# A change to a kernel

A Trainium2 kernel in raw Bass. Each change is traced through the code before it is run; then its result is given, and at the end why.

## The inputs

From the reference program:

~~~python
kernel_name = 'mk_flamingo_gated_d1_seqx_r4_667d55'
~~~

The reference program's inputs, by name, type and shape:

~~~text
x: float32 [8, 112, 256]
ctx_1024: float32 [8, 375, 256]
g_xattn: float32 [1]
g_ffn: float32 [1]
L0_xattn_Wq: float32 [256, 256]
L0_xattn_bq: float32 [256]
L0_xattn_Wk: float32 [256, 256]
L0_xattn_bk: float32 [256]
L0_xattn_Wv: float32 [256, 256]
L0_xattn_bv: float32 [256]
L0_xattn_Wo: float32 [256, 256]
L0_xattn_bo: float32 [256]
L0_ffn_gate_w: float32 [256, 8]
L0_ffn_gate_b: float32 [8]
L0_ffn_sw1: float32 [1, 256, 512]
L0_ffn_sb1: float32 [1, 512]
L0_ffn_sw2: float32 [1, 256, 256]
L0_ffn_sb2: float32 [1, 256]
L0_ffn_rw1: float32 [8, 256, 512]
L0_ffn_rb1: float32 [8, 512]
L0_ffn_rw2: float32 [8, 256, 256]
L0_ffn_rb2: float32 [8, 256]
~~~

## The kernel

This version passes the check below. Parts that the changes do not touch are left out, as marked.

~~~python
# ... lines 1 to 6 stand in the diff
ACT = mybir.ActivationFunctionType
AX = mybir.AxisListType
B, S, D = 8, 112, 256
HEADS, HD = 16, 16
KC = D // 128
TOK = B * S
HALF = TOK // 2
G = 4
NG = HEADS // G
E = 9
ER = 8
F = 256
PIECES = 3
PW = 512
# ... lines 21 to 29 stand in the diff
        def sem(name):
            return ctx.enter_context(nc.semaphore(name))
        x_sb = sb("x_sb", [S, B, D])
        w_hi = sb("w_hi", [128, E * PIECES * PW], F32R)
        w_lo = sb("w_lo", [128, E * PIECES * PW], F32R)
        ident = sb("ident", [128, 128])
        ones_r = sb("ones_r", [128, 128], F32R)
        gate_cols = sb("gate_cols", [128, 2])
        tanh_gate = sb("tanh_gate", [128, 2])
# ... lines 39 to 68 left out
        early = att.enter_context(ExitStack())
        xhat = sb("xhat", [S, B, D], scope=early)
        early.close()
# ... lines 72 to 101 stand in the diff
        sc_ps = [grid(bank[n], S, G, S) for n in (0, 1)]
        pT_ps = [grid(bank[n], S, G, S) for n in (2, 3)]
        oT_ps = grid(bank[4], 128, KC, S)
# ... lines 105 to 113 stand in the diff
        s_ctx = [sem(f"ctx_in{n}") for n in range(2)]
        s_raw = [sem(f"raw_in{j}") for j in range(PIECES)]
# ... lines 116 to 122 stand in the diff
        s_q, s_qt = sem("q_projected"), sem("qT_ready")
        s_tg = sem("tanh_gate_ready")
        s_qn = sem("q_now_ready")
        s_vp = sem("v_pad_ready")
        s_kd = [sem(f"k_diag_in{g}") for g in range(NG)]
        s_sc, s_mk, s_sh, s_ex, s_sum = (
            sem("scores_ready"), sem("scores_masked"), sem("scores_shifted"),
            sem("probs_ready"), sem("sums_ready"))
        s_pt, s_pts, s_pv = sem("probs_transposed"), sem("pT_ready"), sem("pv_done")
        s_rs, s_re, s_rt, s_rts = (
            sem("rsum_ready"), sem("rexp_ready"), sem("rsum_transposed"), sem("rT_ready"))
# ... lines 134 to 147 stand in the diff
            return slice(HD * (h % 8), HD * (h % 8) + HD)
        @block.sync
        def _(sp):
# ... lines 151 to 153 left out
            sp.dma_start(bqk_sb[:, :, :], bqk).then_inc(s_small, 16)
            sp.dma_start(bvo_sb[:, :, :], bvo.partition_broadcast(S)).then_inc(s_small, 16)
# ... lines 156 to 173 left out
            with sp.Fori(0, B // 2 - 1) as p:
                for j in range(PIECES):
                    load_weights(2 * p + 1, j)
                for g in range(NG):
                    sp.wait_ge(s_sc, NG * (2 * p + 1) + g + 1)
                    load_keys(p + 1, g)
                    if g:
                        load_weights(2 * p + 2, g - 1)
            for e in (B - 1, B):
                for j in range(PIECES):
# ... lines 184 to 199 stand in the diff
            nc.gpsimd.memset(ident[:, :], 0.0).then_inc(s_const, 1)
            nc.gpsimd.memset(mask[:, :], 0.0).then_inc(s_const, 1)
            pool.wait_ge(s_const, 2)
            nc.gpsimd.affine_select(out=ident[:, :], in_=ident[:, :], compare_op=ALU.not_equal, fill=1.0,
                                    base=0, pattern=[[-1, 128]], channel_multiplier=1).then_inc(s_const, 1)
            nc.gpsimd.affine_select(out=mask[:, :], in_=mask[:, :], compare_op=ALU.is_ge, fill=NEG,
                                    base=0, pattern=[[-1, S]], channel_multiplier=1).then_inc(s_const, 1)
            nc.gpsimd.memset(k_diag[:, :, :, :, :], 0.0).then_inc(s_zero, 1)
            nc.gpsimd.memset(v_pad[:, :, :, :, :], 0.0).then_inc(s_const, 1)
            nc.gpsimd.memset(ones_r[:, :].bitcast(F32), 1.0).then_inc(s_const, 1)
            def split(e, j):
                    at = bass.ds(PW * (PIECES * e + j), PW)
                    pool.wait_ge(s_whi, PIECES * e + j + 1)
                    nc.gpsimd.tensor_tensor(w_lo[:, at], raw[:, j, :], w_hi[:, at], ALU.subtract)\
                        .then_inc(s_wlo, 1)
            def shift(b, g):
                pool.wait_ge(s_mk, NG * b + g + 1)
# ... lines 217 to 222 stand in the diff
                    if g:
                        split(b, g - 1)
            for j in range(PIECES):
# ... lines 226 to 237 stand in the diff
                for k in range(KC):
                    last = nc.tensor.matmul(ps[:, 0:HALF], w[:, k, m * 128:(m + 1) * 128],
# ... lines 240 to 346 left out
            for n in range(2):
                for b in range(4 * n, 4 * n + 4):
                    pe.wait_ge(s_xh, B + b + 1)
                    for k in range(KC):
                        mm = nc.tensor.transpose(bank[2 * n + k][:, (b % 4) * S:(b % 4 + 1) * S],
                                                 x2n[:, b, k * 128:(k + 1) * 128], ident[0:S, 0:S])
# ... lines 353 to 411 stand in the diff
            for n in range(2):
                act.dma_start(ctxT_sb[:, :, n * HALF:(n + 1) * HALF], ctxT[:, :, n * HALF:(n + 1) * HALF])\
# ... lines 414 to 416 left out
            for n in range(2):
                for m in range(KC):
                    t = 2 * n + m
                    act.wait_ge(s_k, t + 1)
                    nc.scalar.activation(kT[:, m, n * HALF:(n + 1) * HALF], bank[t][:, 0:HALF], ACT.Identity,
                                         bias=bqk_sb[:, 1, m:m + 1]).then_inc(s_kt, 1)
# ... lines 423 to 465 left out
            def attend(i, now=True, before=True, more=True, first=False, second=False):
# ... lines 467 to 480 left out
                    act.wait_ge(s_pv, NG * i)
                if now:
# ... lines 483 to 489 stand in the diff
            with act.Fori(2, B - 1) as i:
                attend(i)
            attend(B - 1, more=False)
            attend(B, now=False, more=False)
# ... lines 494 to 527 stand in the diff
                for b in range(B):
                    if times == 0:
                        if b % (B // 2) == 0:
                            dve.wait_ge(s_x[b // (B // 2)], 16)
                        nc.vector.bn_stats(stats[:, b, :], src[:, b, :]).then_inc(s_st, 1)
# ... lines 533 to 600 left out
            dve.wait_ge(s_const, 4)
            attend(0, before=False, last=False, first=True)
            attend(1, last=False, second=True)
            with dve.Fori(2, B) as i:
                attend(i)
# ... lines 606 to 623 stand in the diff
                ins.then_inc(s_chain, 1)
# ... lines 625 to 631 stand in the diff
            step(nc.vector.tensor_reduce(gsum[:, :], pg[:, :, :], AX.X, ALU.max))
            nc.vector.tensor_tensor(pg[:, :, :], pg[:, :, :], over_e(gsum[:, :]), ALU.subtract).then_inc(s_gexp, 1)
# ... lines 634 to 637 left out
            for n in range(2):
# ... lines 639 to 643 left out
                step(nc.vector.tensor_reduce(first[:, :], eq[:, :, :], AX.X, ALU.min))
                step(nc.vector.tensor_tensor(hot[:, n, :, :], eq[:, :, :], over_e(first[:, :]), ALU.is_equal))
# ... lines 646 to 689 stand in the diff
    import concourse.bacc as bacc
    from concourse.bass_utils import run_bass_kernel_spmd
# ... lines 692 to 698 left out
    ctx = a["ctx_1024"][:, :S, :].transpose(2, 0, 1).reshape(D, TOK)
    arrays = {
# ... lines 701 to 705 left out
        "bvo": np.stack([a["L0_xattn_bv"], a["L0_xattn_bo"]]),
        "gates": np.concatenate([a["g_xattn"], a["g_ffn"]]),
# ... lines 708 to 715 stand in the diff
    out = nc.dram_tensor("out", (B, S, D), F32, kind="ExternalOutput").ap()
    block_kernel(nc, *aps, out)
    r = run_bass_kernel_spmd(nc, [{f"in_{n}": v for n, v in arrays.items()}], core_ids=[0])
    return r.results[0]["out"]
~~~

## The check

Each version is built for the chip and then run in the instruction-level simulator with its race detector on. The run must end, and the outputs must be finite and agree with the reference within bounds. A version can fail by a data race, a semaphore race, a deadlock, NaN or inf, wrong values, a read of memory that it has not written, or a refusal by the build. The simulator fills memory that was never written with NaN and refuses most reads of bytes that still belong to an earlier tile.

## Change 1, to the kernel above

~~~diff
--- before.py
+++ after.py
@@ -1,6 +1,9 @@
 from contextlib import ExitStack
 import concourse.bass as bass
 from concourse import mybir
+BF16 = mybir.dt.bfloat16
+I32 = mybir.dt.int32
+U32 = mybir.dt.uint32
 F32 = mybir.dt.float32
 F32R = mybir.dt.float32r
 ALU = mybir.AluOpType
@@ -21,9 +24,12 @@
 EPS = 1e-5
 NEG = -1e30
 LEAST = -3e38
-BIAS_ROWS = E * 2 * F // 128
-BIAS2_ROWS = E * D // 128
-def block_kernel(nc, x, ctxT, wqT, wkT, wvT, woT, bqk, bvo, gates, gate_w, gate_b, w_all, b_all, out):
+PART = 128
+TOP = 2
+NT = TOP * TOK // PART + ER - 1
+NV = 4
+def block_kernel(nc, x, ctxT, wqT, wkT, wvT, woT, bqk, bvo, gates, gate_w, gate_b, w_all, b_routed,
+                 b1_shared, b2_shared, out):
     with ExitStack() as ctx:
         def sb(name, shape, dt=F32, scope=ctx):
             return scope.enter_context(nc.sbuf_tensor(name, shape, dt))
@@ -72,30 +78,87 @@
         probs = sb("probs", [S, NG, G, S], scope=att)
         att.close()
         x2n = sb("x2n", [S, B, D])
-        x2T = sb("x2T", [128, KC, TOK])
-        x2T_hi = sb("x2T_hi", [128, KC, TOK], F32R)
-        x2T_lo = sb("x2T_lo", [128, KC, TOK], F32R)
         gw_sb = sb("gw_sb", [128, KC, ER])
         gb_sb = sb("gb_sb", [S, ER])
-        b_rows = sb("b_rows", [BIAS_ROWS + BIAS2_ROWS, 128])
-        b_rows_hi = sb("b_rows_hi", [BIAS_ROWS + BIAS2_ROWS, 128], F32R)
-        b_rows_lo = sb("b_rows_lo", [BIAS_ROWS + BIAS2_ROWS, 128], F32R)
-        bias = sb("bias", [128, E * (2 * F + D)], F32R)
+        b1s = sb("b1s", [128, 2 * KC])
+        b1s_half = sb("b1s_half", [128, KC])
+        b2s = sb("b2s", [S, D])
+        bias = sb("bias", [128, 2 * F + D], F32R)
         pg = sb("pg", [S, B, ER])
         pg2 = sb("pg2", [S, B, ER])
-        top = sb("top", [S, 2, B])
+        top = sb("top", [S, TOP, B])
         gsum = sb("gsum", [S, B])
         eq = sb("eq", [S, B, ER])
         first = sb("first", [S, B])
-        hot = sb("hot", [S, 2, B, ER])
+        hot = sb("hot", [S, TOP, B, ER])
+        both = sb("both", [S, 2 * B, ER], BF16)
         iota8 = sb("iota8", [S, B, ER])
-        cw = sb("cw", [S, B, E])
-        acc = sb("acc", [S, B, D])
-        th = sb("th", [S, 2, F])
-        ug = sb("ug", [S, 2, F])
-        gg = sb("gg", [S, 2, F])
-        gT_hi = sb("gT_hi", [128, 2, 2, S], F32R)
-        gT_lo = sb("gT_lo", [128, 2, 2, S], F32R)
+        before = sb("before", [S, S], BF16)
+        ones_b = sb("ones_b", [S, 128], BF16)
+        iota_j = sb("iota_j", [128, ER, 7])
+        less = sb("less", [128, ER, ER])
+        iota_t = sb("iota_t", [128, NT, ER])
+        iota_tok = sb("iota_tok", [S, NT])
+        iota_p = sb("iota_p", [S, PART])
+        row8 = sb("row8", [128, 1])
+        dump = sb("dump", [128, 1])
+        cnt_gt = sb("cnt_gt", [128, ER, 7])
+        tiles = sb("tiles", [128, ER])
+        t_less = sb("t_less", [128, ER, ER])
+        tile0 = sb("tile0", [128, ER])
+        tile_e = sb("tile_e", [128, NT])
+        tile_ei = sb("tile_ei", [1, NT + 1], I32)
+        e_hot = sb("e_hot", [128, NT + 1], F32R)
+        slots = sb("slots", [S, B, ER])
+        slot = sb("slot", [S, TOP * B])
+        slot_ti = sb("slot_ti", [S, TOP * B], I32)
+        slot_t = sb("slot_t", [S, TOP * B])
+        slot_p = sb("slot_p", [S, TOP * B])
+        vals = sb("vals", [S, TOP * B, NV])
+        top_hi = sb("top_hi", [S, TOP * B], F32R)
+        slot_w = sb("slot_w", [128, NT + 1])
+        late = sb("late", [128, NT])
+        empty = sb("empty", [128, NT])
+        smap = sb("smap", [128, NV, NT])
+        tok_i = sb("tok_i", [128, NT + 1], U32)
+        row_i = sb("row_i", [128, NT + 1], U32)
+        match = ctx.enter_context(ExitStack())
+        eq_t = sb("eq_t", [S, TOP * B, NT], scope=match)
+        t_ge = sb("t_ge", [128, NT, ER], scope=match)
+        match.close()
+        xg = sb("xg", [128, 2, D])
+        sel = sb("sel", [128, 2, 1], F32R)
+        gT_hi = sb("gT_hi", [128, 2, 2, 128], F32R)
+        gT_lo = sb("gT_lo", [128, 2, 2, 128], F32R)
+        ye = sb("ye", [128, 2, D])
+        split_b = ctx.enter_context(ExitStack())
+        b_raw = sb("b_raw", [ER, 2 * F + D], scope=split_b)
+        b_hi = sb("b_hi", [ER, 2 * F + D], F32R, scope=split_b)
+        b_lo = sb("b_lo", [ER, 2 * F + D], F32R, scope=split_b)
+        slot_e = sb("slot_e", [S, TOP, B, ER], scope=split_b)
+        split_b.close()
+        xT_hi = sb("xT_hi", [128, 2, KC, 128], F32R)
+        xT_lo = sb("xT_lo", [128, 2, KC, 128], F32R)
+        th = sb("th", [128, 2, F])
+        ug = sb("ug", [128, 2, F])
+        gg = sb("gg", [128, 2, F])
+        acc = x2n
+        route = ctx.enter_context(ExitStack())
+        x2T = sb("x2T", [128, KC, TOK], scope=route)
+        x2T_hi = sb("x2T_hi", [128, KC, TOK], F32R, scope=route)
+        x2T_lo = sb("x2T_lo", [128, KC, TOK], F32R, scope=route)
+        g_sh = x2T
+        gs_hi = sb("gs_hi", [128, KC, TOK], F32R, scope=route)
+        gs_lo = sb("gs_lo", [128, KC, TOK], F32R, scope=route)
+        a_sh = sb("a_sh", [128, HALF], scope=route)
+        u_sh = sb("u_sh", [128, HALF], scope=route)
+        b_sh = sb("b_sh", [128, HALF], scope=route)
+        slot_hot = sb("slot_hot", [S, TOP * B, PART], F32R, scope=route)
+        tile_val = sb("tile_val", [S, TOP * B, NV, NT], F32R, scope=route)
+        route.close()
+        y_back = sb("y_back", [S, TOP, B, D])
+        x_rows = nc.dram_tensor("x_rows", [TOK, D], F32, kind="Internal").ap()
+        y_rows = nc.dram_tensor("y_rows", [TOP * TOK + PART, D], F32, kind="Internal").ap()
         bank = [ctx.enter_context(nc.psum_tensor(f"bank{n}", [128, 512], F32)) for n in range(8)]
         def grid(t, p, n, w):
             return t[0:p, 0:n * w].rearrange("p (n w) -> p n w", n=n)
@@ -105,9 +168,13 @@
         rT_ps = grid(bank[5], 128, KC, S)
         y_ps = bank[6][0:S, 0:D]
         h_ps = [bank[n] for n in (0, 1)]
-        gT_ps = [grid(bank[n], 128, 2, S) for n in (2, 3)]
+        xt_ps = [grid(bank[n], 128, KC, 128) for n in (2, 3)]
+        gt_ps = [grid(bank[n], 128, 2, 128) for n in (6, 7)]
         ye_ps = [bank[n] for n in (4, 5)]
         lg_ps = grid(bank[6], S, B, ER)
+        pos_ps = grid(bank[4], S, B, ER)
+        cnt_ps = bank[5][:, 0:ER]
+        map_ps = grid(bank[7], 128, NV, NT)
         s_wk, s_wv, s_wq, s_small, s_b, s_wo = (
             sem(n) for n in ("wk_in", "wv_in", "wq_in", "small_in", "biases_in", "wo_in"))
         s_x = [sem(f"x_in{n}") for n in range(2)]
@@ -116,7 +183,7 @@
         s_const, s_zero = sem("consts_ready"), sem("zeros_ready")
         s_k, s_kt = sem("k_projected"), sem("kT_ready")
         s_v, s_vs = sem("v_projected"), sem("v_ready")
-        s_st2, s_x2hi = sem("meanvars_ready"), sem("x2T_hi_ready")
+        s_st2 = sem("meanvars_ready")
         s_st, s_stats, s_std, s_rstd, s_xh = (
             sem("stats_ready"), sem("meanvar_ready"), sem("std_ready"), sem("rstd_ready"), sem("xhat_ready"))
         s_xt, s_xts = sem("xhat_transposed"), sem("xhatT_ready")
@@ -134,14 +201,29 @@
         s_on, s_y, s_yb, s_x2 = sem("oT_ready"), sem("y_projected"), sem("y_biased"), sem("x2_ready")
         s_whi, s_wlo = sem("w_hi_ready"), sem("w_lo_ready")
         s_brow, s_bias = sem("bias_rows_split"), sem("bias_in")
+        s_fc = sem("expert_consts_ready")
+        s_x2hi, s_x2t32 = sem("x2T_hi_ready"), sem("x2T_ready")
+        s_xr, s_hot, s_pos, s_cnt = sem("x_rows_stored"), sem("hot_ready"), sem("pos_ready"), sem("counts_ready")
+        s_te, s_eh = sem("tile_experts_ready"), sem("e_hot_ready")
+        s_tv, s_map, s_idx = sem("tile_val_ready"), sem("map_ready"), sem("slot_rows_ready")
+        s_us, s_tha, s_aa, s_bb, s_pu = (
+            sem("shared_up"), sem("shared_tanh"), sem("shared_a"), sem("shared_b"), sem("shared_u"))
+        s_gs, s_gsh, s_gsl, s_ys, s_yse = (
+            sem("shared_g"), sem("shared_g_hi"), sem("shared_g_lo"), sem("shared_y"), sem("shared_y_out"))
+        s_xg = [sem(f"x_gathered{n}") for n in range(2)]
+        s_yw = [sem(f"y_scattered{n}") for n in range(2)]
+        s_xtp, s_xth, s_xtl, s_sel = (
+            sem("xg_transposed"), sem("xT_hi_ready"), sem("xT_lo_ready"), sem("sel_ready"))
+        s_xs, s_rsum = sem("shared_added"), sem("routed_summed")
+        s_yback = [sem(f"y_back_in{b}") for b in range(B)]
         s_gl = sem("gate_in")
         s_chain = sem("router_step")
-        s_x2t, s_x2ts, s_x2lo = sem("x2n_transposed"), sem("x2T_ready"), sem("x2T_lo_ready")
-        s_lg, s_cw = sem("logits_ready"), sem("weights_ready")
+        s_x2t, s_x2lo = sem("x2n_transposed"), sem("x2T_lo_ready")
+        s_lg = sem("logits_ready")
         s_gexp = sem("gate_exp_ready")
-        s_h, s_th, s_ug, s_gg, s_gt, s_gth, s_gtl, s_ye, s_acc = (
+        s_h, s_th, s_ug, s_gg, s_gt, s_gth, s_gtl, s_ye, s_yo = (
             sem("h_ready"), sem("tanh_ready"), sem("u_ready"), sem("g_ready"), sem("g_transposed"),
-            sem("gT_hi_ready"), sem("gT_lo_ready"), sem("ye_ready"), sem("acc_ready"))
+            sem("gT_hi_ready"), sem("gT_lo_ready"), sem("ye_ready"), sem("ye_weighted"))
         s_fin, s_out = sem("out_ready"), sem("out_stored")
         block = ctx.enter_context(nc.Block())
         def head_rows(h):
@@ -184,16 +266,29 @@
                     load_weights(e, j)
             sp.wait_ge(s_x2, B)
             sp.wait_ge(s_wlo, PIECES * E)
-            sp.dma_start(b_rows[:, :], b_all).then_inc(s_b, 16)
             sp.dma_start(gw_sb[:, :, :], gate_w).then_inc(s_gl, 16)
             sp.dma_start(gb_sb[:, :], gate_b.partition_broadcast(S)).then_inc(s_gl, 16)
+            sp.dma_start(b_raw[:, :], b_routed).then_inc(s_b, 16)
+            sp.dma_start(b1s[:, :], b1_shared).then_inc(s_b, 16)
+            sp.dma_start(b2s[:, :], b2_shared.partition_broadcast(S)).then_inc(s_b, 16)
+            for n in range(2):
+                half = slice(n * B // 2, (n + 1) * B // 2)
+                sp.wait_ge(s_xh, B + (n + 1) * B // 2)
+                sp.dma_start(x_rows.rearrange("(b s) d -> s b d", s=S)[:, half, :], x2n[:, half, :])\
+                    .then_inc(s_xr, 16)
             sp.wait_ge(s_brow, 2)
-            sp.wait_ge(s_zero, 2)
-            sp.dma_start(bias[0:1, :].bitcast(F32), b_rows_hi[:, :].bitcast(F32)).then_inc(s_bias, 16)
-            sp.dma_start(bias[1:2, :].bitcast(F32), b_rows_lo[:, :].bitcast(F32)).then_inc(s_bias, 16)
+            sp.wait_ge(s_fc, 1)
+            sp.dma_start(bias[0:ER, :].bitcast(F32), b_hi[:, :].bitcast(F32)).then_inc(s_bias, 16)
+            sp.dma_start(bias[ER:2 * ER, :].bitcast(F32), b_lo[:, :].bitcast(F32)).then_inc(s_bias, 16)
+            for n in range(2):
+                sp.wait_ge(s_yw[n], 16 * ((NT + 1 - n) // 2))
+            for b in range(B):
+                sp.dma_start(y_back[:, :, b, :],
+                             y_rows[0:TOP * TOK, :].rearrange("(k b s) d -> s k b d", k=TOP, s=S)[:, :, b, :])\
+                    .then_inc(s_yback[b], 16)
             for b in range(B):
                 sp.wait_ge(s_fin, b + 1)
-                sp.dma_start(out[b], x2n[:, b, :]).then_inc(s_out, 16)
+                sp.dma_start(out[b], acc[:, b, :]).then_inc(s_out, 16)
             sp.wait_ge(s_out, 16 * B)
         @block.gpsimd
         def _(pool):
@@ -217,6 +312,11 @@
                 nc.gpsimd.tensor_tensor(sc_sb[:, g % 2, :, :], sc_sb[:, g % 2, :, :],
                                         rowmax[:, g % 2, :].unsqueeze(2).to_broadcast([S, G, S]), ALU.subtract)\
                     .then_inc(s_sh, 1)
+            def shared_low(t):
+                m, at = t % 2, slice(t // 2 * HALF, (t // 2 + 1) * HALF)
+                pool.wait_ge(s_gsh, t + 1)
+                nc.gpsimd.tensor_tensor(gs_lo[:, m, at], g_sh[:, m, at], gs_hi[:, m, at], ALU.subtract)\
+                    .then_inc(s_gsl, 1)
             with pool.Fori(0, B) as b:
                 for g in range(NG):
                     shift(b, g)
@@ -226,12 +326,63 @@
                 split(E - 1, j)
             pool.wait_ge(s_wlo, PIECES * E)
             pool.wait_ge(s_x2, B)
-            nc.gpsimd.memset(bias[:, :].bitcast(F32), 0.0).then_inc(s_zero, 1)
-            nc.gpsimd.iota(iota8[:, :, :], pattern=[[0, B], [1, ER]], base=0, channel_multiplier=0,
-                           allow_small_or_imprecise_dtypes=True).then_inc(s_const, 1)
-            nc.gpsimd.memset(acc[:, :, :], 0.0).then_inc(s_const, 1)
-            nc.gpsimd.memset(cw[:, :, ER:E], 1.0).then_inc(s_const, 1)
-        N_CONST_ATT, N_CONST = 6, 9
+            nc.gpsimd.memset(bias[:, :].bitcast(F32), 0.0).then_inc(s_fc, 1)
+            small = dict(allow_small_or_imprecise_dtypes=True)
+            nc.gpsimd.iota(iota8[:, :, :], pattern=[[0, B], [1, ER]], base=0, channel_multiplier=0, **small)
+            nc.gpsimd.iota(iota_j[:, :, :], pattern=[[0, ER], [PART, 7]], base=0, channel_multiplier=0, **small)
+            nc.gpsimd.iota(iota_t[:, :, :], pattern=[[1, NT], [0, ER]], base=0, channel_multiplier=0, **small)
+            nc.gpsimd.iota(iota_tok[:, :], pattern=[[1, NT]], base=0, channel_multiplier=0, **small)
+            nc.gpsimd.iota(iota_p[:, :], pattern=[[1, PART]], base=0, channel_multiplier=0, **small)
+            nc.gpsimd.iota(row8[:, :], pattern=[[0, 1]], base=0, channel_multiplier=1, **small).then_inc(s_fc, 1)
+            nc.gpsimd.iota(dump[:, :], pattern=[[0, 1]], base=-TOP * TOK, channel_multiplier=-1, **small)
+            nc.gpsimd.iota(vals[:, :, 1], pattern=[[S, TOP * B]], base=0, channel_multiplier=1, **small)
+            nc.gpsimd.memset(vals[:, :, 0], 1.0)
+            nc.gpsimd.memset(ones_b[:, :], 1.0)
+            nc.gpsimd.memset(both[:, 0:B, :], 0.0)
+            nc.gpsimd.memset(before[:, :], 1.0)
+            nc.gpsimd.memset(less[:, :, :], 1.0).then_inc(s_fc, 1)
+            pool.wait_ge(s_fc, 3)
+            nc.gpsimd.affine_select(out=before[:, :], in_=before[:, :], compare_op=ALU.is_gt, fill=0.0,
+                                    base=0, pattern=[[1, S]], channel_multiplier=-1)
+            nc.gpsimd.affine_select(out=less[:, :, :], in_=less[:, :, :], compare_op=ALU.is_gt, fill=0.0,
+                                    base=0, pattern=[[1, ER], [-1, ER]], channel_multiplier=0).then_inc(s_fc, 1)
+            for n in range(2):
+                for k in range(KC):
+                    at = slice(n * HALF, (n + 1) * HALF)
+                    pool.wait_ge(s_x2t32, 2 * n + k + 1)
+                    pool.wait_ge(s_x2hi, 2 * n + k + 1)
+                    nc.gpsimd.tensor_tensor(x2T_lo[:, k, at], x2T[:, k, at], x2T_hi[:, k, at], ALU.subtract)\
+                        .then_inc(s_x2lo, 1)
+            for n in range(2):
+                for m in range(KC):
+                    t = 2 * n + m
+                    at = slice(n * HALF, (n + 1) * HALF)
+                    pool.wait_ge(s_aa, t + 1)
+                    nc.gpsimd.tensor_tensor(u_sh[:, :], u_sh[:, :], a_sh[:, :], ALU.mult).then_inc(s_pu, 1)
+                    pool.wait_ge(s_bb, t + 1)
+                    pool.wait_ge(s_pu, t + 1)
+                    nc.gpsimd.tensor_tensor(g_sh[:, m, at], u_sh[:, :], b_sh[:, :], ALU.mult).then_inc(s_gs, 1)
+                    if t:
+                        shared_low(t - 1)
+            shared_low(3)
+            def gather(t):
+                if t >= 2:
+                    pool.wait_ge(s_xtp, t - 1)
+                nc.gpsimd.indirect_dma_start(
+                    xg[:, t % 2, :], None, x_rows, bass.IndirectOffsetOnAxis(ap=tok_i[:, t:t + 1], axis=0),
+                    bounds_check=TOK - 1).then_inc(s_xg[t % 2], 16)
+            def scatter(t):
+                pool.wait_ge(s_yo, t + 1)
+                nc.gpsimd.indirect_dma_start(
+                    y_rows, bass.IndirectOffsetOnAxis(ap=row_i[:, t:t + 1], axis=0), ye[:, t % 2, :], None,
+                    bounds_check=TOP * TOK + PART - 1).then_inc(s_yw[t % 2], 16)
+            pool.wait_ge(s_idx, 1)
+            pool.wait_ge(s_xr, 32)
+            for t in range(NT + 4):
+                if t >= 4:
+                    scatter(t - 4)
+                if t < NT:
+                    gather(t)
         @block.tensor
         def _(pe):
             def project(ps, w, rhs, m, n):
@@ -353,59 +504,124 @@
                 mm.then_inc(s_x2t, 1)
             pe.wait_ge(s_gl, 32)
             for b in range(B):
-                pe.wait_ge(s_x2ts, KC * (b // 4 + 1))
+                pe.wait_ge(s_x2t32, KC * (b // 4 + 1))
                 for k in range(KC):
                     mm = nc.tensor.matmul(lg_ps[:, b, :], x2T[:, k, b * S:(b + 1) * S], gw_sb[:, k, :],
                                           start=(k == 0), stop=(k == KC - 1))
             mm.then_inc(s_lg, 1)
-            def split_product(ps, parts_hi, parts_lo, col, width, bias_at):
-                nc.tensor.matmul(ps, ones_r[:, 0:S], bias[:, bass.ds(bias_at, width)], start=True, stop=False)
+            SHARED = (E - 1) * PIECES * PW
+            def shared_up(n):
+                for m in range(KC):
+                    for half in range(2):
+                        if n == 0:
+                            pe.wait_ge(s_x2hi, 4)
+                        else:
+                            pe.wait_ge(s_bb if half else s_aa, m + 1)
+                        for k in range(KC):
+                            at = SHARED + k * PW + half * F + m * 128
+                            terms = ((w_hi, x2T_hi), (w_hi, x2T_lo), (w_lo, x2T_hi))
+                            for i, (w, xt) in enumerate(terms):
+                                mm = nc.tensor.matmul(bank[2 * m + half][:, 0:HALF], w[:, at:at + 128],
+                                                      xt[:, k, n * HALF:(n + 1) * HALF],
+                                                      start=(k == 0 and i == 0), stop=(k == KC - 1 and i == 2))
+                        mm.then_inc(s_us, 1)
+            pe.wait_ge(s_wlo, PIECES * E)
+            pe.wait_ge(s_x2lo, 4)
+            shared_up(0)
+            pe.wait_ge(s_fc, 4)
+            pe.wait_ge(s_hot, 1)
+            nc.tensor.matmul(pos_ps, before[:, :], both[:, B:, :], start=True, stop=False)
+            for back in range(1, B):
+                mm = nc.tensor.matmul(pos_ps, ones_b[:, 0:S], both[:, B - back:2 * B - back, :],
+                                      start=False, stop=(back == B - 1))
+            mm.then_inc(s_pos, 1)
+            for b in range(B):
+                mm = nc.tensor.matmul(cnt_ps, ones_b[:, :], both[:, B + b, :], start=(b == 0), stop=(b == B - 1))
+            mm.then_inc(s_cnt, 1)
+            shared_up(1)
+            pe.wait_ge(s_tv, 2)
+            for kb in range(TOP * B):
+                mm = nc.tensor.matmul(map_ps, slot_hot[:, kb, :], tile_val[:, kb, :, :],
+                                      start=(kb == 0), stop=(kb == TOP * B - 1))
+            mm.then_inc(s_map, 1)
+            pe.wait_ge(s_te, 1)
+            for p in range(B // 2):
+                pe.wait_ge(s_gsl, 2 * (p // 2 + 1))
+                if p >= 2:
+                    pe.wait_ge(s_yse, p - 1)
+                for b in (2 * p, 2 * p + 1):
+                    ps = ye_ps[p % 2][0:S, (b % 2) * D:(b % 2 + 1) * D]
+                    t = slice(b * S, (b + 1) * S)
+                    for k in range(KC):
+                        at = SHARED + KC * PW + k * D
+                        terms = ((gs_hi, w_hi), (gs_hi, w_lo), (gs_lo, w_hi))
+                        for i, (g, w) in enumerate(terms):
+                            mm = nc.tensor.matmul(ps, g[:, k, t], w[:, at:at + D],
+                                                  start=(k == 0 and i == 0), stop=(k == KC - 1 and i == 2))
+                mm.then_inc(s_ys, 1)
+            def split_product(ps, par, parts_hi, parts_lo, col, width, bias_at):
+                nc.tensor.matmul(ps, sel[:, par, :].to_broadcast([128, 128]), bias[:, bias_at:bias_at + width],
+                                 start=True, stop=False)
                 for k in range(KC):
                     rh = w_hi[:, bass.ds(col + k * width, width)]
                     rl = w_lo[:, bass.ds(col + k * width, width)]
-                    nc.tensor.matmul(ps, parts_hi[k], rh, start=False, stop=False)
-                    nc.tensor.matmul(ps, parts_hi[k], rl, start=False, stop=False)
-                    mm = nc.tensor.matmul(ps, parts_lo[k], rh, start=False, stop=(k == KC - 1))
+                    nc.tensor.matmul(ps, parts_hi[:, par, k, :], rh, start=False, stop=False)
+                    nc.tensor.matmul(ps, parts_hi[:, par, k, :], rl, start=False, stop=False)
+                    mm = nc.tensor.matmul(ps, parts_lo[:, par, k, :], rh, start=False, stop=(k == KC - 1))
                 return mm
-            def up(e, b, first):
-                if not (first and b < 2):
-                    pe.wait_ge(s_gg, B * e + b - 1)
-                t = slice(b * S, (b + 1) * S)
-                split_product(h_ps[b % 2][0:S, :], [x2T_hi[:, k, t] for k in range(KC)],
-                              [x2T_lo[:, k, t] for k in range(KC)],
-                              e * (PIECES * PW), 2 * F, e * (2 * F)).then_inc(s_h, 1)
-            def turn_g(e, b, first):
-                pe.wait_ge(s_gg, B * e + b + 1)
-                if not (first and b < 2):
-                    pe.wait_ge(s_gtl, B * e + b - 1)
+            def turn_x(t, par, first):
+                pe.wait_ge(s_xg[par], (t // 2 + 1) * 16)
+                if not first:
+                    pe.wait_ge(s_xtl, t - 1)
+                for k in range(KC):
+                    mm = nc.tensor.transpose(xt_ps[par][:, k, :], xg[:, par, k * 128:(k + 1) * 128], ident[:, :])
+                mm.then_inc(s_xtp, 1)
+            def up(t, par, col, first):
+                pe.wait_ge(s_xtl, t + 1)
+                pe.wait_ge(s_sel, t + 1)
+                if not first:
+                    pe.wait_ge(s_gg, t - 1)
+                split_product(h_ps[par][:, :], par, xT_hi, xT_lo, col, 2 * F, 0).then_inc(s_h, 1)
+            def turn_g(t, par, first):
+                pe.wait_ge(s_gg, t + 1)
+                if not first:
+                    pe.wait_ge(s_gtl, t - 1)
                 for k in range(2):
-                    mm = nc.tensor.transpose(gT_ps[b % 2][:, k, :], gg[:, b % 2, k * 128:(k + 1) * 128],
-                                             ident[0:S, 0:S])
+                    mm = nc.tensor.transpose(gt_ps[par][:, k, :], gg[:, par, k * 128:(k + 1) * 128], ident[:, :])
                 mm.then_inc(s_gt, 1)
-            def down(e, b, first):
-                pe.wait_ge(s_gtl, B * e + b + 1)
-                if not (first and b < 2):
-                    pe.wait_ge(s_acc, B * e + b - 1)
-                split_product(ye_ps[b % 2][0:S, 0:D], [gT_hi[:, b % 2, k, :] for k in range(2)],
-                              [gT_lo[:, b % 2, k, :] for k in range(2)],
-                              e * (PIECES * PW) + 2 * PW, D, E * 2 * F + e * D).then_inc(s_ye, 1)
-            def expert(e, first):
-                for b in range(B):
-                    up(e, b, first)
-                    if not first or b >= 1:
-                        turn_g(*((e, b - 1) if b >= 1 else (e - 1, B - 1)), first)
-                    if not first or b >= 2:
-                        down(*((e, b - 2) if b >= 2 else (e - 1, B - 2 + b)), first)
-            pe.wait_ge(s_wlo, PIECES * E)
+            def down(t, par, col, first):
+                pe.wait_ge(s_gtl, t + 1)
+                if not first:
+                    pe.wait_ge(s_yo, t - 1)
+                split_product(ye_ps[par][:, 0:D], par, gT_hi, gT_lo, col + 2 * PW, D, 2 * F).then_inc(s_ye, 1)
+            def column(t):
+                e = pe.value_load(tile_ei[0:1, bass.ds(t, 1)], min_val=0, max_val=ER - 1)
+                return e * (PIECES * PW)
+            def tile_step(t, par, first=False, second=False, third=False, more=True):
+                col = column(t)
+                up(t, par, col, first or second)
+                if more:
+                    turn_x(t + 1, 1 - par, first)
+                if not first:
+                    turn_g(t - 1, 1 - par, second or third)
+                if not (first or second):
+                    down(t - 2, par, column(t - 2), third)
             pe.wait_ge(s_bias, 32)
-            pe.wait_ge(s_x2lo, 4)
-            pe.wait_ge(s_const, N_CONST)
-            expert(0, True)
-            with pe.Fori(1, E) as e:
-                expert(e, False)
-            turn_g(E - 1, B - 1, False)
-            down(E - 1, B - 2, False)
-            down(E - 1, B - 1, False)
+            pe.wait_ge(s_yse, B // 2)
+            pe.wait_ge(s_te, 2)
+            pe.wait_ge(s_idx, 1)
+            turn_x(0, 0, True)
+            tile_step(0, 0, first=True)
+            tile_step(1, 1, second=True)
+            tile_step(2, 0, third=True)
+            tile_step(3, 1)
+            with pe.Fori(4, NT - 1, 2) as t:
+                tile_step(t, 0)
+                tile_step(t + 1, 1)
+            tile_step(NT - 1, 0, more=False)
+            turn_g(NT - 1, 0, False)
+            down(NT - 2, 1, column(NT - 2), False)
+            down(NT - 1, 0, column(NT - 1), False)
         @block.scalar
         def _(act):
             act.dma_start(wk_sb[:, :, :], wkT).then_inc(s_wk, 16)
@@ -483,7 +699,7 @@
                     take_values(i)
             act.wait_ge(s_qt, 2 * KC)
             act.wait_ge(s_vs, B // 2)
-            act.wait_ge(s_const, N_CONST_ATT)
+            act.wait_ge(s_const, 6)
             take_queries(0)
             attend(0, before=False, first=True)
             attend(1, second=True)
@@ -494,34 +710,80 @@
             nc.scalar.preload_act_table(ACT.Sqrt)
             act.wait_ge(s_stats, 2)
             nc.scalar.activation(std[:, :], std[:, :], ACT.Sqrt).then_inc(s_std, 1)
+            nc.scalar.preload_act_table(ACT.Exp)
             for n in range(2):
                 act.wait_ge(s_x2t, n + 1)
                 for k in range(KC):
-                    nc.scalar.activation(x2T[:, k, n * HALF:(n + 1) * HALF], bank[2 * n + k][:, 0:HALF],
-                                         ACT.Copy).then_inc(s_x2ts, 1)
+                    src, at = bank[2 * n + k][:, 0:HALF], slice(n * HALF, (n + 1) * HALF)
+                    nc.scalar.activation(x2T[:, k, at], src, ACT.Copy).then_inc(s_x2t32, 1)
+                for k in range(KC):
+                    src, at = bank[2 * n + k][:, 0:HALF], slice(n * HALF, (n + 1) * HALF)
+                    nc.scalar.activation(x2T_hi[:, k, at], src, ACT.Copy).then_inc(s_x2hi, 1)
+            act.wait_ge(s_b, 48)
+            nc.scalar.activation(b1s_half[:, :], b1s[:, 0:KC], ACT.Copy, scale=0.5).then_inc(s_tha, 1)
             act.wait_ge(s_gexp, 1)
             nc.scalar.activation(pg[:, :, :], pg[:, :, :], ACT.Exp).then_inc(s_gexp, 1)
-            def tile(e, b, skip_first, up=True, before=True):
-                if up:
-                    act.wait_ge(s_h, B * e + b + 1)
-                    if not (skip_first and b < 2):
-                        act.wait_ge(s_ug, B * e + b - 1)
-                    nc.scalar.activation(th[:, b % 2, :], h_ps[b % 2][0:S, 0:F], ACT.Tanh, scale=0.5)\
-                        .then_inc(s_th, 1)
-            def take_g(e, b, skip_first):
-                act.wait_ge(s_gt, B * e + b + 1)
-                if not (skip_first and b < 2):
-                    act.wait_ge(s_ye, B * e + b - 1)
-                nc.scalar.activation(gT_hi[:, b % 2, :, :], gT_ps[b % 2], ACT.Copy).then_inc(s_gth, 1)
-            def expert(e, first):
-                for b in range(B):
-                    tile(e, b, first)
-                    if not first or b >= 1:
-                        take_g(*((e, b - 1) if b >= 1 else (e - 1, B - 1)), first)
-            expert(0, True)
-            with act.Fori(1, E) as e:
-                expert(e, False)
-            take_g(E - 1, B - 1, False)
+            act.wait_ge(s_tha, 1)
+            for t in range(4):
+                m, at = t % 2, slice(t // 2 * HALF, (t // 2 + 1) * HALF)
+                act.wait_ge(s_us, 2 * t + 1)
+                if t:
+                    act.wait_ge(s_gs, t)
+                nc.scalar.activation(b_sh[:, :], bank[2 * m][:, 0:HALF], ACT.Tanh, bias=b1s_half[:, m:m + 1],
+                                     scale=0.5).then_inc(s_tha, 1)
+                nc.scalar.activation(a_sh[:, :], bank[2 * m][:, 0:HALF], ACT.Identity, bias=b1s_half[:, m:m + 1],
+                                     scale=0.5)
+                act.wait_ge(s_tha, t + 2)
+                nc.scalar.activation(u_sh[:, :], b_sh[:, :], ACT.Copy, bias=1.0).then_inc(s_aa, 1)
+                act.wait_ge(s_us, 2 * t + 2)
+                act.wait_ge(s_aa, t + 1)
+                nc.scalar.activation(b_sh[:, :], bank[2 * m + 1][:, 0:HALF], ACT.Identity,
+                                     bias=b1s[:, KC + m:KC + m + 1]).then_inc(s_bb, 1)
+                act.wait_ge(s_gs, t + 1)
+                nc.scalar.activation(gs_hi[:, m, at], g_sh[:, m, at], ACT.Copy).then_inc(s_gsh, 1)
+            def take_x(t, par, first):
+                act.wait_ge(s_xtp, t + 1)
+                if not first:
+                    act.wait_ge(s_h, t - 1)
+                nc.scalar.activation(xT_hi[:, par, :, :], xt_ps[par], ACT.Copy).then_inc(s_xth, 1)
+            def tanh_a(t, par, first):
+                act.wait_ge(s_h, t + 1)
+                if not first:
+                    act.wait_ge(s_ug, t - 1)
+                nc.scalar.activation(th[:, par, :], h_ps[par][:, 0:F], ACT.Tanh, scale=0.5).then_inc(s_th, 1)
+            def take_g(t, par, first):
+                act.wait_ge(s_gt, t + 1)
+                if not first:
+                    act.wait_ge(s_ye, t - 1)
+                nc.scalar.activation(gT_hi[:, par, :, :], gt_ps[par], ACT.Copy).then_inc(s_gth, 1)
+            def weigh(t, par, first):
+                act.wait_ge(s_ye, t + 1)
+                if not first:
+                    act.wait_ge(s_yw[par], (t // 2) * 16)
+                nc.scalar.activation(ye[:, par, :], ye_ps[par][:, 0:D], ACT.Copy, scale=slot_w[:, bass.ds(t, 1)])\
+                    .then_inc(s_yo, 1)
+            def tile_step(t, par, first=False, second=False, third=False, fourth=False, more=True, now=True):
+                if now:
+                    if more:
+                        take_x(t + 1, 1 - par, first)
+                    tanh_a(t, par, first or second)
+                if not first:
+                    take_g(t - 1, 1 - par, second or third)
+                if not (first or second):
+                    weigh(t - 2, par, third or fourth)
+            act.wait_ge(s_idx, 1)
+            act.wait_ge(s_bias, 32)
+            take_x(0, 0, True)
+            tile_step(0, 0, first=True)
+            tile_step(1, 1, second=True)
+            tile_step(2, 0, third=True)
+            tile_step(3, 1, fourth=True)
+            with act.Fori(4, NT - 1, 2) as t:
+                tile_step(t, 0)
+                tile_step(t + 1, 1)
+            tile_step(NT - 1, 0, more=False)
+            tile_step(NT, 1, now=False)
+            weigh(NT - 1, 0, False)
         @block.vector
         def _(dve):
             def norm(src, dst, times):
@@ -606,18 +868,10 @@
             attend(B, now=False)
             residual(B - 1)
             norm(x_sb, x2n, 1)
-            dve.wait_ge(s_b, 16)
-            nc.vector.tensor_copy(b_rows_hi[:, :], b_rows[:, :]).then_inc(s_brow, 1)
+            dve.wait_ge(s_b, 48)
+            nc.vector.tensor_copy(b_hi[:, :], b_raw[:, :]).then_inc(s_brow, 1)
             dve.wait_ge(s_brow, 1)
-            nc.vector.tensor_tensor(b_rows_lo[:, :], b_rows[:, :], b_rows_hi[:, :], ALU.subtract).then_inc(s_brow, 1)
-            for n in range(2):
-                for k in range(KC):
-                    at = slice(n * HALF, (n + 1) * HALF)
-                    dve.wait_ge(s_x2ts, 2 * n + k + 1)
-                    nc.vector.tensor_copy(x2T_hi[:, k, at], x2T[:, k, at]).then_inc(s_x2hi, 1)
-                    dve.wait_ge(s_x2hi, 2 * n + k + 1)
-                    nc.vector.tensor_tensor(x2T_lo[:, k, at], x2T[:, k, at], x2T_hi[:, k, at], ALU.subtract)\
-                        .then_inc(s_x2lo, 1)
+            nc.vector.tensor_tensor(b_lo[:, :], b_raw[:, :], b_hi[:, :], ALU.subtract).then_inc(s_brow, 1)
             steps = [0]
             def step(ins):
                 steps[0] += 1
@@ -625,7 +879,7 @@
                 dve.wait_ge(s_chain, steps[0])
             def over_e(t):
                 return t.unsqueeze(2).to_broadcast([S, B, ER])
-            dve.wait_ge(s_const, N_CONST)
+            dve.wait_ge(s_fc, 4)
             dve.wait_ge(s_gl, 32)
             dve.wait_ge(s_lg, 1)
             step(nc.vector.tensor_tensor(pg[:, :, :], lg_ps, gb_sb[:, :].unsqueeze(1).to_broadcast([S, B, ER]), ALU.add))
@@ -646,44 +900,108 @@
                 if n == 0:
                     step(nc.vector.scalar_tensor_tensor(out=pg2[:, :, :], in0=hot[:, 0, :, :], scalar=-4.0,
                                                         in1=pg[:, :, :], op0=ALU.mult, op1=ALU.add))
-            step(nc.vector.tensor_tensor(eq[:, :, :], hot[:, 0, :, :], over_e(top[:, 0, :]), ALU.mult))
-            step(nc.vector.tensor_tensor(pg2[:, :, :], hot[:, 1, :, :], over_e(top[:, 1, :]), ALU.mult))
-            step(nc.vector.tensor_tensor(cw[:, :, 0:ER], eq[:, :, :], pg2[:, :, :], ALU.add))
-            def gate(e, b, first):
-                h = h_ps[b % 2]
-                dve.wait_ge(s_th, B * e + b + 1)
-                nc.vector.scalar_tensor_tensor(out=ug[:, b % 2, :], in0=th[:, b % 2, :], scalar=1.0,
-                                               in1=h[0:S, 0:F], op0=ALU.add, op1=ALU.mult).then_inc(s_ug, 1)
-                dve.wait_ge(s_ug, B * e + b + 1)
-                if not (first and b < 2):
-                    dve.wait_ge(s_gt, B * e + b - 1)
-                nc.vector.scalar_tensor_tensor(out=gg[:, b % 2, :], in0=ug[:, b % 2, :], scalar=0.5,
-                                               in1=h[0:S, F:2 * F], op0=ALU.mult, op1=ALU.mult).then_inc(s_gg, 1)
-            def take_low(e, b):
-                dve.wait_ge(s_gth, B * e + b + 1)
-                nc.vector.tensor_tensor(gT_lo[:, b % 2, :, :], gT_ps[b % 2], gT_hi[:, b % 2, :, :], ALU.subtract)\
+            dve.wait_ge(s_fc, 4)
+            nc.vector.tensor_tensor(both[:, B:, :], hot[:, 0, :, :], hot[:, 1, :, :], ALU.add).then_inc(s_hot, 1)
+            KB = TOP * B
+            top16 = top[:, :, :].rearrange("p k b -> p (k b)")
+            step(nc.vector.tensor_copy(top_hi[:, :], top16))
+            nc.vector.tensor_copy(vals[:, :, 2], top_hi[:, :].bitcast(F32))
+            nc.vector.tensor_tensor(vals[:, :, 3], top16, top_hi[:, :].bitcast(F32), ALU.subtract)
+            step(nc.vector.tensor_scalar(late[:, 0:1], row8[:, :], ER - 0.5, -float(ER), ALU.is_ge, ALU.mult))
+            step(nc.vector.tensor_tensor(row8[:, :], row8[:, :], late[:, 0:1], ALU.add))
+            dve.wait_ge(s_cnt, 1)
+            step(nc.vector.tensor_tensor(cnt_gt[:, :, :], iota_j[:, :, :],
+                                         cnt_ps.unsqueeze(2).to_broadcast([128, ER, 7]), ALU.is_lt))
+            step(nc.vector.tensor_reduce(tiles[:, :], cnt_gt[:, :, :], AX.X, ALU.add))
+            step(nc.vector.tensor_tensor(t_less[:, :, :], less[:, :, :],
+                                         tiles[:, :].unsqueeze(1).to_broadcast([128, ER, ER]), ALU.mult))
+            step(nc.vector.tensor_reduce(tile0[:, :], t_less[:, :, :], AX.X, ALU.add))
+            dve.wait_ge(s_pos, 1)
+            step(nc.vector.scalar_tensor_tensor(out=slots[:, :, :],
+                                                in0=tile0[0:S, :].unsqueeze(1).to_broadcast([S, B, ER]),
+                                                scalar=float(PART), in1=pos_ps, op0=ALU.mult, op1=ALU.add))
+            for k in range(TOP):
+                last = nc.vector.tensor_tensor(slot_e[:, k, :, :], hot[:, k, :, :], slots[:, :, :], ALU.mult)
+            step(last)
+            step(nc.vector.tensor_reduce(slot[:, :], slot_e[:, :, :, :].rearrange("p k b e -> p (k b) e"), AX.X, ALU.add))
+            step(nc.vector.tensor_scalar(slot_ti[:, :], slot[:, :], PART / 2 - 0.5, 1.0 / PART, ALU.subtract, ALU.mult))
+            step(nc.vector.tensor_copy(slot_t[:, :], slot_ti[:, :]))
+            step(nc.vector.scalar_tensor_tensor(out=slot_p[:, :], in0=slot_t[:, :], scalar=-float(PART),
+                                                in1=slot[:, :], op0=ALU.mult, op1=ALU.add))
+            step(nc.vector.tensor_tensor(eq_t[:, :, :], iota_tok[:, :].unsqueeze(1).to_broadcast([S, KB, NT]),
+                                         slot_t[:, :].unsqueeze(2).to_broadcast([S, KB, NT]), ALU.is_equal))
+            nc.vector.tensor_tensor(tile_val[:, :, :, :], eq_t[:, :, :].unsqueeze(2).to_broadcast([S, KB, NV, NT]),
+                                    vals[:, :, :].unsqueeze(3).to_broadcast([S, KB, NV, NT]), ALU.mult).then_inc(s_tv, 1)
+            nc.vector.tensor_tensor(slot_hot[:, :, :], iota_p[:, :].unsqueeze(1).to_broadcast([S, KB, PART]),
+                                    slot_p[:, :].unsqueeze(2).to_broadcast([S, KB, PART]), ALU.is_equal).then_inc(s_tv, 1)
+            step(nc.vector.tensor_tensor(t_ge[:, :, :], iota_t[:, :, :],
+                                         tile0[:, :].unsqueeze(1).to_broadcast([128, NT, ER]), ALU.is_ge))
+            step(nc.vector.tensor_reduce(tile_e[:, :], t_ge[:, :, :], AX.X, ALU.add))
+            step(nc.vector.tensor_scalar(tile_e[:, :], tile_e[:, :], -1.0, None, ALU.add))
+            nc.vector.tensor_copy(tile_ei[0:1, 0:NT], tile_e[0:1, :]).then_inc(s_te, 1)
+            nc.vector.tensor_scalar(e_hot[:, 0:NT], tile_e[:, :], row8[:, 0:1], None, ALU.is_equal).then_inc(s_te, 1)
+            dve.wait_ge(s_map, 1)
+            step(nc.vector.tensor_copy(smap[:, :, :], map_ps))
+            nc.vector.tensor_tensor(slot_w[:, 0:NT], smap[:, 2, :], smap[:, 3, :], ALU.add)
+            nc.vector.tensor_scalar(late[:, :], smap[:, 1, :], TOK - 0.5, -float(TOK), ALU.is_ge, ALU.mult)
+            step(nc.vector.tensor_scalar(empty[:, :], smap[:, 0, :], 1.0, dump[:, 0:1], ALU.subtract, ALU.mult))
+            nc.vector.tensor_tensor(tok_i[:, 0:NT], late[:, :], smap[:, 1, :], ALU.add)
+            nc.vector.tensor_tensor(row_i[:, 0:NT], empty[:, :], smap[:, 1, :], ALU.add).then_inc(s_idx, 1)
+            dve.wait_ge(s_xr, 32)
+            for p in range(B // 2):
+                dve.wait_ge(s_ys, p + 1)
+                nc.vector.tensor_tensor(acc[:, 2 * p:2 * p + 2, :], grid(ye_ps[p % 2], S, 2, D),
+                                        b2s[:, :].unsqueeze(1).to_broadcast([S, 2, D]), ALU.add).then_inc(s_yse, 1)
+            def add_shared(b):
+                dve.wait_ge(s_yse, b // 2 + 1)
+                nc.vector.scalar_tensor_tensor(out=x_sb[:, b, :], in0=acc[:, b, :], scalar=tanh_gate[0:S, 1:2],
+                                               in1=x_sb[:, b, :], op0=ALU.mult, op1=ALU.add).then_inc(s_xs, 1)
+            def take_x(t, par, first):
+                if not first:
+                    dve.wait_ge(s_ye, t - 1)
+                nc.vector.tensor_copy(sel[:, par, :], e_hot[:, bass.ds(t, 1)]).then_inc(s_sel, 1)
+                dve.wait_ge(s_xth, t + 1)
+                nc.vector.tensor_tensor(xT_lo[:, par, :, :], xt_ps[par], xT_hi[:, par, :, :], ALU.subtract)\
+                    .then_inc(s_xtl, 1)
+            def gate(t, par, first):
+                dve.wait_ge(s_th, t + 1)
+                nc.vector.scalar_tensor_tensor(out=ug[:, par, :], in0=th[:, par, :], scalar=1.0,
+                                               in1=h_ps[par][:, 0:F], op0=ALU.add, op1=ALU.mult).then_inc(s_ug, 1)
+                dve.wait_ge(s_ug, t + 1)
+                if not first:
+                    dve.wait_ge(s_gt, t - 1)
+                nc.vector.scalar_tensor_tensor(out=gg[:, par, :], in0=ug[:, par, :], scalar=0.5,
+                                               in1=h_ps[par][:, F:2 * F], op0=ALU.mult, op1=ALU.mult).then_inc(s_gg, 1)
+            def take_g(t, par):
+                dve.wait_ge(s_gth, t + 1)
+                nc.vector.tensor_tensor(gT_lo[:, par, :, :], gt_ps[par], gT_hi[:, par, :, :], ALU.subtract)\
                     .then_inc(s_gtl, 1)
-            def collect(e, b):
-                dve.wait_ge(s_ye, B * e + b + 1)
-                nc.vector.scalar_tensor_tensor(out=acc[:, b, :], in0=ye_ps[b % 2][0:S, 0:D],
-                                               scalar=cw[:, b, bass.ds(e, 1)], in1=acc[:, b, :],
-                                               op0=ALU.mult, op1=ALU.add).then_inc(s_acc, 1)
-            def expert(e, first):
-                for b in range(B):
-                    gate(e, b, first)
-                    if not first or b >= 1:
-                        take_low(*((e, b - 1) if b >= 1 else (e - 1, B - 1)))
-                    if not first or b >= 2:
-                        collect(*((e, b - 2) if b >= 2 else (e - 1, B - 2 + b)))
-            expert(0, True)
-            with dve.Fori(1, E) as e:
-                expert(e, False)
-            take_low(E - 1, B - 1)
-            collect(E - 1, B - 2)
-            collect(E - 1, B - 1)
-            dve.wait_ge(s_acc, B * E)
+            def tile_step(t, par, first=False, second=False, more=True):
+                if more:
+                    take_x(t + 1, 1 - par, first)
+                gate(t, par, first or second)
+                if not first:
+                    take_g(t - 1, 1 - par)
+            dve.wait_ge(s_bias, 32)
+            take_x(0, 0, True)
+            tile_step(0, 0, first=True)
+            tile_step(1, 1, second=True)
             for b in range(B):
-                nc.vector.scalar_tensor_tensor(out=x2n[:, b, :], in0=acc[:, b, :], scalar=tanh_gate[0:S, 1:2],
+                add_shared(b)
+            tile_step(2, 0)
+            tile_step(3, 1)
+            with dve.Fori(4, NT - 1, 2) as t:
+                tile_step(t, 0)
+                tile_step(t + 1, 1)
+            tile_step(NT - 1, 0, more=False)
+            take_g(NT - 1, 0)
+            dve.wait_ge(s_xs, B)
+            for b in range(B):
+                dve.wait_ge(s_yback[b], 16)
+                nc.vector.tensor_tensor(acc[:, b, :], y_back[:, 0, b, :], y_back[:, 1, b, :], ALU.add)\
+                    .then_inc(s_rsum, 1)
+                dve.wait_ge(s_rsum, b + 1)
+                nc.vector.scalar_tensor_tensor(out=acc[:, b, :], in0=acc[:, b, :], scalar=tanh_gate[0:S, 1:2],
                                                in1=x_sb[:, b, :], op0=ALU.mult, op1=ALU.add).then_inc(s_fin, 1)
 def kernel(**inputs):
     import numpy as np
@@ -708,8 +1026,9 @@
         "gate_w": rows(a["L0_ffn_gate_w"]),
         "gate_b": a["L0_ffn_gate_b"],
         "w_all": np.ascontiguousarray(np.concatenate([w1, w2], axis=1).reshape(E * PIECES, 128, PW)),
-        "b_all": np.concatenate([a["L0_ffn_rb1"].ravel(), a["L0_ffn_sb1"].ravel(),
-                                 a["L0_ffn_rb2"].ravel(), a["L0_ffn_sb2"].ravel()]).reshape(-1, 128),
+        "b_routed": np.ascontiguousarray(np.concatenate([a["L0_ffn_rb1"], a["L0_ffn_rb2"]], axis=1)),
+        "b1_shared": np.ascontiguousarray(a["L0_ffn_sb1"].reshape(2 * KC, 128).T),
+        "b2_shared": a["L0_ffn_sb2"].reshape(D),
     }
     nc = bacc.Bacc("TRN2", target_bir_lowering=False, num_devices=1)
     aps = [nc.dram_tensor(f"in_{n}", v.shape, F32, kind="ExternalInput").ap() for n, v in arrays.items()]
~~~

### Trace

1. The diff, hunk by hunk.
 - Imports and constants: BF16, I32 and U32 are added; PART=128, TOP=2, NT=2*896/128+7=21, NV=4.
 - Buffers: routing tables are added; `match`, `split_b` and `route` scopes are closed so that `xg`, `xT_hi..gg` and `y_back` reuse their bytes; `acc = x2n`, `g_sh = x2T`; DRAM `x_rows` and `y_rows`.
 - PSUM views: `xt_ps` banks 2, 3; `gt_ps` 6, 7; `pos_ps` 4; `cnt_ps` 5; `map_ps` 7.
 - Semaphores: shared, routing and tile families.
 - sync: bias loads, `x_rows` store, `y_back` loads, output.
 - gpsimd: constants, `x2T_lo`, shared products, gathers and scatters.
 - tensor: shared expert, counts, map, then tile steps over 21 tiles.
 - scalar: hi copies, shared activations, tile steps.
 - vector: routing arithmetic, shared sum, tile steps, final sum.
 - host: bias arrays are repacked.

2. Space reuse. `split_b` holds 3*3072+512=9728 bytes, and `xT_hi..gg` then take 5*2048=10240 over it. Could `xT_hi` overwrite `b_raw` too early? ACT waits `act.wait_ge(s_bias, 32)` before `take_x(0, 0, True)`, and those DMAs follow `s_brow` 2, so both bias reads are over. DVE has the same wait. `eq_t` and `t_ge` (1344+672 bytes) lie under `xg`; the gather waits `s_idx`, which DVE raises after `s_map`, and PE raises that after `s_tv` 2. Closed.

3. Constants and index arithmetic. `before[p, m]` keeps 1 where m-p>0, and the seven shifted matmuls over `both` add the earlier batches, so `pos_ps` is a rank within the expert. `slot_ti` takes (slot-63.5)/128, within 0.497 of the tile number, which suits rounding to nearest. `vals[:, :, 1]` is 112*kb+p, at most 1791; `late` removes 896 for the second choice; an empty slot gives (0-1)*dump = 1792+p, inside the 1920 rows. `row8` matches expert e on partitions e and e+8, the hi and lo bias rows. These agree.

4. Shared expert. Does ACT overwrite `u_sh` while Pool reads it? For t>0 ACT waits `s_gs` t, which Pool raises after both products. `b_sh` is rewritten after `s_aa` t+1, which the copy out of it raises. `shared_up(1)` rewrites bank 2m after `s_aa` m+1 and bank 2m+1 after `s_bb` m+1, behind ACT's reads. Pool's `shared_low(t - 1)` needs `s_gsh` t, raised by ACT after `s_gs` t, already reached. No cycle here.

5. Gather and scatter counts. `gather(t)` waits `s_xtp` t-1, the transpose of tile t-2, so one gather is in flight per semaphore. Even scatters number 11 and odd ones 10, matching `16 * ((NT + 1 - n) // 2)`. `scatter(t)` and `scatter(t+1)` can be in flight together, and two empty slots on the same p would both name row 1792+p. Nothing orders these DRAM writes; those rows are never read, but the accesses overlap. This is a possible race if the run gets as far as two scatters.

6. Tile pipeline on PE. The order inside `tile_step` is `up(t)`, `turn_x(t + 1)`, `turn_g(t - 1)`, `down(t - 2)`.
 - Step 0: `up(0)`, `turn_x(1)`.
 - Step 1: `up(1)`, `turn_x(2)`, `turn_g(0)`; no down, since `if not (first or second)` excludes it.
 - Step 2: `up(2)`, `turn_x(3)`, `turn_g(1)`, `down(0)`.
 `down` is the only printed raiser of `s_ye` after the change; the shared product raises `s_ys`. So `s_ye` first reaches 1 at `down(0)`, after `up(2)` on PE.

7. What `up(2)` needs, besides `s_gg` 1 from `gate(0)`: `pe.wait_ge(s_xtl, t + 1)` and `pe.wait_ge(s_sel, t + 1)`, both 3. On DVE `s_sel` and `s_xtl` are raised once per `take_x`, so the third comes from `take_x(2)`.

8. DVE's order. `take_x(0, 0, True)` raises `s_sel` to 1. `tile_step(0, 0, first=True)` calls `take_x(1, 1, True)`, unguarded, giving 2, then `gate(0)`. `tile_step(1, 1, second=True)` calls `take_x(t + 1, 1 - par, first)` with `first` False, so `take_x(2, 0, False)`. Its first line is `dve.wait_ge(s_ye, t - 1)`, which with t=2 waits for `s_ye` 1, that is `down(0)`.

9. Is this a true cycle? DVE stands at `s_ye` 1 before raising the third `s_sel`. PE stands at `up(2)` until that third `s_sel`, and `down(0)` is behind it in the same PE stream. Could PE run `down(0)` ahead? By the Trainium skill's tensor engine page only weight loads are pulled ahead and matmuls stay in program order; besides, a wait in the stream stands before. Could another engine raise `s_sel` or `s_ye`? In the printed code `s_sel` is raised only in DVE's `take_x`, `s_ye` only in PE's `down`. Neither can move.

10. The others at that point. Before stopping, DVE cannot reach `gate(1)`, which follows `take_x(2)` in the same step; PE's `up(1)` had `s_sel` 2 and `s_xtl` 2, so it ran. PE's `turn_x(2)` needs `s_xtl` 1, met; `turn_g(0)` needs `s_gg` 1 from `gate(0)`, met. PE therefore arrives at `up(2)`. ACT can do `take_x(2)` after `s_h` 1, `tanh_a(1)` and `take_g(0)`, and then waits on `turn_x(3)`. `weigh(0)` waits `s_ye` 1 and never runs, so no scatter starts and the overlap of step 5 is not reached. SP waits on `s_yw` for ever.

11. Is the cycle dependent on data or timing? The waits are plain counts in unrolled Python before the `Fori`; every schedule meets them. The intent of the guard is to keep `sel` of parity 0 until `down(0)` has read its bias selector, yet with two slots the selector for tile 2 is asked for before PE has issued that down.

12. Weighing. Routing arithmetic, space reuse and the shared expert close. The scatter overlap on spare rows is only possible and lies beyond the stop. The circular wait between `take_x(2)` on DVE and `up(2)`/`down(0)` on PE is certain and comes first; the forecast is a hang at tile 2.

Verdict before the run: it deadlocks (chance of passing: 3 in 100).

### Result

The version deadlocked.

~~~text
DeadlockException: Deadlock detected!
simulate(): machine quiescent with 17 timeline(s) still parked — deadlock:
  core 0 I-1339: parked on SemWait { wait: SyncWait { sync_type: semaphore, id: 184, ant_name: Some("xT_lo_ready"), wait_mode: sem_ge_imm, wait_value: Some(3), wait_reg: None }, receive_overhead_ns: 12 }
  core 0 I-2190: parked on SemWait { wait: SyncWait { sync_type: semaphore, id: 182, ant_name: Some("xg_transposed"), wait_mode: sem_ge_imm, wait_value: Some(4), wait_reg: None }, receive_overhead_ns: 4 }
  core 0 I-2648: parked on SemWait { wait: SyncWait { sync_type: semaphore, id: 209, ant_name: Some("ye_ready"), wait_mode: sem_ge_imm, wait_value: Some(1), wait_reg: None }, receive_overhead_ns: 7 }
[cut]
~~~

## Trying a fix

Steps 6 to 9 found it: `xT_lo_ready` 3 is PE's `up(2)`, `ye_ready` 1 DVE's `take_x(2)`, `xg_transposed` 4 ACT's `take_x(3)`; the list is cut. Up and down need separate selector slots, so that tile 2's selector no longer waits for `down(0)`.

~~~diff
--- before.py
+++ after.py
@@ -128,5 +128,5 @@
         match.close()
         xg = sb("xg", [128, 2, D])
-        sel = sb("sel", [128, 2, 1], F32R)
+        sel = sb("sel", [128, 4, 1], F32R)
         gT_hi = sb("gT_hi", [128, 2, 2, 128], F32R)
         gT_lo = sb("gT_lo", [128, 2, 2, 128], F32R)
@@ -561,5 +561,6 @@
                 mm.then_inc(s_ys, 1)
             def split_product(ps, par, parts_hi, parts_lo, col, width, bias_at):
-                nc.tensor.matmul(ps, sel[:, par, :].to_broadcast([128, 128]), bias[:, bias_at:bias_at + width],
+                nc.tensor.matmul(ps, sel[:, par + (2 if bias_at else 0), :].to_broadcast([128, 128]),
+                                 bias[:, bias_at:bias_at + width],
                                  start=True, stop=False)
                 for k in range(KC):
@@ -959,5 +960,5 @@
             def take_x(t, par, first):
                 if not first:
-                    dve.wait_ge(s_ye, t - 1)
+                    dve.wait_ge(s_h, t - 1)
                 nc.vector.tensor_copy(sel[:, par, :], e_hot[:, bass.ds(t, 1)]).then_inc(s_sel, 1)
                 dve.wait_ge(s_xth, t + 1)
@@ -975,4 +976,5 @@
             def take_g(t, par):
                 dve.wait_ge(s_gth, t + 1)
+                nc.vector.tensor_copy(sel[:, 2 + par, :], e_hot[:, bass.ds(t, 1)])
                 nc.vector.tensor_tensor(gT_lo[:, par, :, :], gt_ps[par], gT_hi[:, par, :, :], ALU.subtract)\
                     .then_inc(s_gtl, 1)
~~~

`take_x(t)` now waits for `up(t - 2)`, which PE issues a step earlier. The down slot is written after `s_gth` t+1, behind ACT's wait for `down(t - 2)`, and `s_gtl` publishes it. Each remaining wait points to earlier work. `sel` grows by 8 bytes per partition. The copy carries no increment and leans on DVE order, as `tok_i` does. The overlapping scatters of step 5 now run and remain the main risk. Chance of passing: 66 in 100.

The patched version failed with a data race.

~~~text
RaceCondition: Single-core race (core 0)
WRITE(y_rows) without proper synchronization with prior op WRITE(y_rows) that updates y_scattered1 to 144, but this WRITE only waited on y_scattered1 >= 128. Both are SDMA packets (numbered per (queue, engine) ring, over the whole run, in the order their producers registered them): prior is packet #38 on SWDGE queue 0 (qPoolDynamic) engine 0; current is packet #39 on SWDGE queue 0 (qPoolDynamic) engine 0: same ring (engine 0), but no packet from #38 up to (not including) #39 carries DMB or WB, and a bit on the later packet itself orders nothing before it. Remedy: DMB or WB on the earlier packe [cut]
[cut]
~~~

### A second try, on top of the first

The deadlock is gone; the scatter overlap of step 5, which it hid, now shows. The message, cut at the end, compares two writes of `y_rows`. `s_yw[1]` reaches 144 at its ninth scatter, tile 17. The later write knew only 128: `weigh(17)` waits (17 // 2) * 16, so it is likely `scatter(18)`. Nothing makes Pool wait for `scatter(17)` first; one ring does not order a write after an earlier write. Rows of filled slots differ, but `empty` sends each empty slot on partition p to row 1792+p in every tile, so neighbouring tiles can collide. The change's `scatter` set this off. A repair can order tile t's scatter after tile t-1's completion, or separate the spare rows. One wait in `scatter` covers every pair and needs no memory.

~~~diff
--- before.py
+++ after.py
@@ -374,4 +374,6 @@
             def scatter(t):
                 pool.wait_ge(s_yo, t + 1)
+                if t:
+                    pool.wait_ge(s_yw[(t - 1) % 2], ((t - 1) // 2 + 1) * 16)
                 nc.gpsimd.indirect_dma_start(
                     y_rows, bass.IndirectOffsetOnAxis(ap=row_i[:, t:t + 1], axis=0), ye[:, t % 2, :], None,
~~~

For tile 18 the new wait asks `s_yw[1]` for 144, the full count of tile 17; every other pair follows alike. That earlier scatter is already issued, and its completion depends on nothing later, so no cycle arises. Later increments of the same semaphore are issued after the wait. Within one scatter the rows are distinct. What remains unseen is the tail: `y_back`, the final sums and the values, whose waits trace clean. Chance of passing: 85 in 100.

The patched version passed the check.

The run confirms that both faults are gone and that the outputs agree in the simulator; the patched version was not run on a chip. The selector split is a cure. The wait in `scatter` adds more order than needed: only the spare rows can collide, yet each scatter now waits for the whole one before it, so two neighbouring scatters no longer overlap. Spare rows of its own for each tile would keep that.

## Why change 1 failed

The rule for the hang comes from the code: a wait cannot be met by an increment that lies behind it through another engine's in-order stream. Before the change the bias stationary was the constant `ones_r`, so there was no selector to rewrite. A chip would hang too: the waits are fixed counts, and the Trainium skill's page on hangs names unsatisfiable semaphore waits as a cause. The chip was not run.

The second rule: two DMAs that would write the same bytes must be ordered, as by a completion wait between them, or have separate places to write. A wait for the scatter two tiles back says nothing of the neighbour's. Before the change the experts' sums went into `acc` on DVE, with no scatter to order. `y_back` reads only `y_rows[0:TOP * TOK, :]`, so this overlap alone could not change the output.

The trace in hindsight. The forecast was right, by the real cause. Steps 6 to 9 decided it, with step 8 placing the `s_ye` 1 wait before DVE's third increments.

Step 9 is inexact in "PE stands at `up(2)` until that third `s_sel`": `up` waits `s_xtl` first, and the message shows `xT_lo_ready` at 3. Both third increments sit behind the same DVE wait, so the ring is the same.

Step 5 called the overlap of scatters a possible race. The second run shows it is real once the hang is gone; that the shared rows are the spare ones follows from the code, since the printed part of the message names no row.

Step 3's rounding to nearest was assumed; the passing run agrees with it in the simulator only.

To carry over. When a software pipeline over a fixed number of slots shares one small buffer between an early stage and a late stage, unroll the first reuse of a slot on each engine. Where one engine issues both stages, check that the late stage's increment comes before the early stage that waits for it, directly or through another engine.
